# A change to a kernel

A Trainium2 kernel in Tile. Each change is traced through the code before it is run; then its result is given, and at the end why.

## The inputs

From the reference program:

~~~python
kernel_name = 'mk_conv_preact_d2_conv_nhwc32_4b165c'
def setup_inputs(seed: int = 0):
    np.random.seed(seed)
    _w = jnp.asarray
    def _rec_inputs():
        import jax
        import jax.numpy as jnp
        _gk = jax.random.key(seed)
        x = -0.0002928 + 1 * jax.random.normal(jax.random.fold_in(_gk, 1), (16, 256, 32, 32), jnp.float32)
        return x
    x = _rec_inputs()
    def _L0_conv_setup():
        import jax, jax.numpy as jnp
        import numpy as np
        B, C, W, H = (16, 256, 32, 32)
        HEADS = 4
        key = jax.random.key(seed)
        ks = jax.random.split(key, 9)
        d = C // HEADS
        return {'x': jax.random.normal(ks[0], (B, C, W, H), jnp.float32), 'Wq': jax.random.normal(ks[1], (C, C), jnp.float32) * 0.05, 'bq': jax.random.normal(ks[2], (C,), jnp.float32) * 0.05, 'Wk': jax.random.normal(ks[3], (C, C), jnp.float32) * 0.05, 'bk': jax.random.normal(ks[4], (C,), jnp.float32) * 0.05, 'Wv': jax.random.normal(ks[5], (C, C), jnp.float32) * 0.05, 'bv': jax.random.normal(ks[6], (C,), jnp.float32) * 0.05, 'rel_h': jax.random.normal(ks[7], (1, HEADS, d, 1, H), jnp.float32), 'rel_w': jax.random.normal(ks[8], (1, HEADS, d, W, 1), jnp.float32)}
    _L0_conv_all = _L0_conv_setup()
    _L0_conv_in = {k: v for k, v in _L0_conv_all.items() if k in ('Wq', 'bq', 'Wk', 'bk', 'Wv', 'bv', 'rel_h', 'rel_w', )}
    del _L0_conv_all
    def _L1_conv_setup():
        import jax, jax.numpy as jnp
        import numpy as np
        B, C, W, H = (16, 256, 32, 32)
        HEADS = 4
        key = jax.random.key(seed)
        ks = jax.random.split(key, 9)
        d = C // HEADS
        return {'x': jax.random.normal(ks[0], (B, C, W, H), jnp.float32), 'Wq': jax.random.normal(ks[1], (C, C), jnp.float32) * 0.05, 'bq': jax.random.normal(ks[2], (C,), jnp.float32) * 0.05, 'Wk': jax.random.normal(ks[3], (C, C), jnp.float32) * 0.05, 'bk': jax.random.normal(ks[4], (C,), jnp.float32) * 0.05, 'Wv': jax.random.normal(ks[5], (C, C), jnp.float32) * 0.05, 'bv': jax.random.normal(ks[6], (C,), jnp.float32) * 0.05, 'rel_h': jax.random.normal(ks[7], (1, HEADS, d, 1, H), jnp.float32), 'rel_w': jax.random.normal(ks[8], (1, HEADS, d, W, 1), jnp.float32)}
    _L1_conv_all = _L1_conv_setup()
    _L1_conv_in = {k: v for k, v in _L1_conv_all.items() if k in ('Wq', 'bq', 'Wk', 'bk', 'Wv', 'bv', 'rel_h', 'rel_w', )}
    del _L1_conv_all
    return {
        "x": x,
        "L0_conv_Wq": _L0_conv_in["Wq"],
        "L0_conv_bq": _L0_conv_in["bq"],
        "L0_conv_Wk": _L0_conv_in["Wk"],
        "L0_conv_bk": _L0_conv_in["bk"],
        "L0_conv_Wv": _L0_conv_in["Wv"],
        "L0_conv_bv": _L0_conv_in["bv"],
        "L0_conv_rel_h": _L0_conv_in["rel_h"],
        "L0_conv_rel_w": _L0_conv_in["rel_w"],
        "L1_conv_Wq": _L1_conv_in["Wq"],
        "L1_conv_bq": _L1_conv_in["bq"],
        "L1_conv_Wk": _L1_conv_in["Wk"],
        "L1_conv_bk": _L1_conv_in["bk"],
        "L1_conv_Wv": _L1_conv_in["Wv"],
        "L1_conv_bv": _L1_conv_in["bv"],
        "L1_conv_rel_h": _L1_conv_in["rel_h"],
        "L1_conv_rel_w": _L1_conv_in["rel_w"],
    }
~~~

## The kernel

This version passes the check below.

~~~python
from contextlib import ExitStack
from itertools import chain
import concourse.bass as bass
import concourse.tile as tile
from concourse import mybir
from concourse.masks import make_identity
from concourse._compat import with_exitstack
F32 = mybir.dt.float32
F32R = mybir.dt.float32r
I32 = mybir.dt.int32
AF = mybir.ActivationFunctionType
ALU = mybir.AluOpType
AX = mybir.AxisListType
SYNC = mybir.DependencyInfo(mybir.DependencyClass.Sync, mybir.DependencyReason.DATA)
P = 128
HALF = 512
G = 16
EPS = 1e-5
SHIFT = 36.0
DEN_LO = 1e-22
DEN_HI = 1e24
class Shape:
    def __init__(self, x, layers):
        self.B, self.C, self.W, self.H = x.shape
        self.N = self.W * self.H
        self.NL = len(layers)
        self.HEADS = layers[0]["rel_h"].shape[1]
        self.D = self.C // self.HEADS
        self.CC = self.C // P
        self.NT = self.N // P
        self.NH = self.N // HALF
        self.GT = self.H // G
        self.COUNT = self.C * self.W * self.GT
        assert (self.D, self.CC, self.NT, self.NH, self.NL) == (64, 2, 8, 2, 2)
def flat(ap):
    return ap.rearrange("p w h -> p (w h)")
def rows(t, h):
    return t.rearrange("p c (w h) -> p (c w) h", h=h)
@with_exitstack
def fast_path(ctx, tc, sh, x, layers, out, W, den_all, token):
    nc = tc.nc
    B, C, H, N, CC, NT, NH, D, GT = (
        sh.B, sh.C, sh.H, sh.N, sh.CC, sh.NT, sh.NH, sh.D, sh.GT
    )
    NL = sh.NL
    Q = NT // 2
    XH = HALF // H
    xpool = ctx.enter_context(tc.tile_pool(name="xpool", bufs=5))
    gnpool = ctx.enter_context(tc.tile_pool(name="gnpool", bufs=2))
    small = ctx.enter_context(tc.tile_pool(name="small", bufs=2))
    kqpool = ctx.enter_context(tc.tile_pool(name="kqpool", bufs=2))
    vpool = ctx.enter_context(tc.tile_pool(name="vpool", bufs=2))
    ppool = ctx.enter_context(tc.tile_pool(name="ppool", bufs=12))
    apool = ctx.enter_context(tc.tile_pool(name="apool", bufs=3))
    fpool = ctx.enter_context(tc.tile_pool(name="fpool", bufs=2))
    opool = ctx.enter_context(tc.tile_pool(name="opool", bufs=2))
    dpool = ctx.enter_context(tc.tile_pool(name="dpool", bufs=2, space=bass.MemoryType.DRAM))
    ps_s = ctx.enter_context(tc.tile_pool(name="ps_s", bufs=1, space=bass.MemoryType.PSUM))
    xt = {}
    def load_x(b):
        xt[b] = xpool.tile([P, CC, N], F32, tag="x", name=f"x_{b}")
        for cc in range(CC):
            nc.sync.dma_start(xt[b][:, cc, :], flat(x[b, cc * P : (cc + 1) * P]))
    def load_raw(name, parts):
        raw = ppool.tile([P, 2, HALF], F32, tag="p", name=name)
        for a, (l, part) in enumerate(parts):
            nc.sync.dma_start(
                raw[:, a, :].rearrange("p (oc c) -> p oc c", c=C),
                layers[l][part].rearrange("(oc p) c -> p oc c", p=P),
            )
        return raw, parts
    def transposed(tag, raw, parts):
        ps = psum2(tag, raw.name + "_t")
        for a in range(2):
            for cc in range(CC):
                for oc in range(CC):
                    nc.tensor.transpose(
                        ps[:, a, cc * C + oc * P : cc * C + (oc + 1) * P],
                        raw[:, a, oc * C + cc * P : oc * C + (cc + 1) * P],
                        W.ident,
                    )
        for a, (l, part) in enumerate(parts):
            w = {"Wq": W.wq, "Wk": W.wk, "Wv": W.wv}[part][l]
            nc.scalar.copy(w.rearrange("p a c -> p (a c)"), ps[:, a, :])
    units = [(b, 0) for b in range(3)]
    for b in range(3, B):
        units += [(b - 3, 1), (b, 0)]
    units += [(b, 1) for b in range(B - 3, B)]
    NU = len(units)
    ks, qs, abt, vts, xns = {}, {}, {}, {}, {}
    def psum2(tag, name):
        return ps_s.tile([P, 2, HALF], F32, tag=tag, name=name)
    QUARTERS = slice(0, D), slice(D, P)
    LO, HI = QUARTERS
    BANKS = ((LO, 0), (HI, 1)), ((LO, 1), (HI, 0))
    def stretches(products):
        done = []
        def word():
            if len(done) == 1:
                done.append(nc.gpsimd.memset(token, 0.0).ins)
                tc.add_manual_dep(done[1], done[0].name, SYNC, reason="first stretch done")
        def of(t):
            if t == 1:
                word()
            for ins in products(t):
                if t == 0:
                    done[:] = [ins.ins]
                elif len(done) == 2:
                    tc.add_manual_dep(ins.ins, done.pop().name, SYNC, reason="second stretch")
        of.word = word
        return of
    reds, negs, sums, rss = {}, {}, {}, {}
    def grouped(t, g):
        return t.rearrange("p c (w g t) -> p g (c w) t", g=G, t=GT)[:, g]
    def of_group(u, g, func, into, **bias):
        junk = small.tile([P, CC * sh.W, GT], F32, tag="junk", name=f"junk_{u}_{g}")
        nc.scalar.activation(
            junk, grouped(xt[units[u][0]], g), func, accum_out=into[:, g : g + 1], **bias
        )
    def norm_sums(u, gs):
        if u not in reds:
            reds[u] = small.tile([P, G], F32, tag="red", name=f"red_{u}")
        for g in gs:
            of_group(u, g, AF.Identity, reds[u])
    def zeroed(tag, name):
        pm = psum2(tag, name)[:, 0, :G]
        nc.vector.memset(pm, 0.0)
        return pm
    def mean_of_rows(pm, red):
        def products(t):
            for c in QUARTERS:
                yield nc.tensor.matmul(
                    pm[c, :], W.avg[QUARTERS[t], :D], red[QUARTERS[t], :],
                    start=False, stop=True, skip_group_check=True,
                )
        return stretches(products)
    def norm_mean(u, pm):
        def out_of_psum():
            negs[u] = small.tile([P, G], F32, tag="neg", name=f"neg_{u}")
            nc.scalar.mul(negs[u], pm, -1.0)
            sums[u] = small.tile([P, G], F32, tag="sum", name=f"sum_{u}")
        return mean_of_rows(pm, reds.pop(u)), out_of_psum
    def norm_squares(u, gs):
        for g in gs:
            of_group(u, g, AF.Square, sums[u], bias=negs[u][:, g : g + 1])
    def norm_var(u, pm):
        def out_of_psum():
            var = small.tile([P, G], F32, tag="var", name=f"var_{u}")
            nc.scalar.activation(var, pm, AF.Identity, bias=W.eps)
            rstd = small.tile([P, G], F32, tag="rstd", name=f"rstd_{u}")
            nc.gpsimd.tensor_tensor(rstd, var, W.mhalf[:, :G], ALU.pow)
            shift = small.tile([P, G], F32, tag="nshift", name=f"nshift_{u}")
            nc.gpsimd.tensor_tensor(shift, negs.pop(u), rstd, ALU.mult)
            rss[u] = (rstd, shift)
            xns[u] = gnpool.tile([P, CC, N], F32, tag="gn", name=f"xn_{u}")
        return mean_of_rows(pm, sums.pop(u)), out_of_psum
    def norm_apply(u, gs):
        rstd, shift = rss[u]
        for g in gs:
            nc.scalar.activation(
                grouped(xns[u], g),
                grouped(xt[units[u][0]], g),
                AF.Identity,
                bias=shift[:, g : g + 1],
                scale=rstd[:, g : g + 1],
            )
    def project(u, pr, which, pk):
        l = units[u][1]
        w, bias = (W.wk, W.bk) if which == "k" else (W.wq, W.bq)
        def products(t):
            for cc in range(CC):
                for rs, nh in BANKS[t]:
                    for h, c in enumerate(QUARTERS):
                        c0 = pr * P + h * D
                        yield nc.tensor.matmul(
                            pk[c, nh, :],
                            w[l][rs, cc, c0 : c0 + D],
                            xns[u][rs, cc, nh * HALF : (nh + 1) * HALF],
                            start=(t == 0 and cc == 0),
                            stop=(t == 1 and cc == CC - 1),
                            skip_group_check=True,
                        )
        def out_of_psum():
            t = kqpool.tile([P, N], F32, tag=which, name=f"{which}_{u}_{pr}")
            nc.scalar.activation(
                t.rearrange("p (a n) -> p a n", a=NH), pk, AF.Identity, bias=bias[l][:, pr : pr + 1]
            )
            (ks if which == "k" else qs)[u, pr] = t
        return stretches(products), out_of_psum
    def values(u, g, pv):
        l = units[u][1]
        if g == 0:
            vts[u] = vpool.tile([P, NT, C], F32, tag="v", name=f"v_{u}")
        pv = pv.rearrange("p a (b c) -> p a b c", c=C)
        def products(t):
            for i in range(2):
                for cc in range(CC):
                    for rs, a in BANKS[t]:
                        for x, c in enumerate(QUARTERS):
                            j0 = (4 * g + 2 * a + i) * P + x * D
                            yield nc.tensor.matmul(
                                pv[c, a, i, :],
                                xns[u][rs, cc, j0 : j0 + D],
                                W.wv[l][rs, cc, :],
                                start=(t == 0 and cc == 0 and i == 0),
                                stop=(t == 1 and cc == CC - 1 and i == 1),
                                skip_group_check=True,
                            )
        def out_of_psum():
            nc.scalar.copy(
                vts[u][:, 4 * g : 4 * g + 4, :].rearrange("p (a b) c -> p a b c", a=2), pv
            )
        return stretches(products), out_of_psum
    def positions(u, pr, pa):
        l = units[u][1]
        pa = pa.rearrange("p h (e r) -> p h e r", r=D)
        def products(t):
            if t == 1:
                return
            for j in range(NT):
                for rs, h in BANKS[0]:
                    for x, c in enumerate(QUARTERS):
                        j0 = j * P + x * D
                        yield nc.tensor.matmul(
                            pa[c, h, j, :],
                            qs[u, pr][rs, j0 : j0 + D],
                            W.rel[l][rs, pr, :],
                            start=(j == 0),
                            stop=(j == NT - 1),
                            skip_group_check=True,
                        )
        def out_of_psum():
            abt[u, pr] = kqpool.tile([P, 2, NT, D], F32, tag="abt", name=f"abt_{u}_{pr}")
            nc.scalar.copy(abt[u, pr], pa)
        return stretches(products), out_of_psum
    seeds, probs, accs, outs = {}, {}, {}, {}
    def seed(blk, j, tag):
        u, pr, half = blk
        ps = psum2(tag, f"ps_{u}_{pr}_{half}_{j}")
        ab = abt[u, pr][:, :, j, :]
        nc.vector.tensor_tensor(
            ps.rearrange("p h (w y) -> p h w y", y=H),
            ab[:, :, :H].unsqueeze(2).to_broadcast([P, 2, XH, H]),
            ab[:, :, H + half * XH : H + (half + 1) * XH]
            .unsqueeze(3)
            .to_broadcast([P, 2, XH, H]),
            ALU.add,
        )
        seeds[blk, j] = ps
    def scores(blk, j):
        u, pr, half = blk
        ps = seeds.pop((blk, j))
        for h, hs in enumerate(QUARTERS):
            for x, c in enumerate(QUARTERS):
                j0 = j * P + x * D
                nc.tensor.matmul(
                    ps[c, h, :],
                    ks[u, pr][hs, j0 : j0 + D],
                    qs[u, pr][hs, half * HALF : (half + 1) * HALF],
                    start=False,
                    stop=True,
                    skip_group_check=True,
                )
        p = ppool.tile([P, 2, HALF], F32, tag="p", name=f"p_{u}_{pr}_{half}_{j}")
        nc.scalar.activation(p, ps, AF.Exp, bias=W.shift)
        probs[blk, j] = p
    def add_up(blk, j):
        u, pr, half = blk
        if j == 0:
            return
        if j == 1:
            accs[blk] = apool.tile([P, 2, HALF], F32, tag="acc", name=f"acc_{u}_{pr}_{half}")
            nc.vector.tensor_tensor(accs[blk], probs[blk, 0], probs[blk, 1], ALU.add)
        else:
            nc.vector.tensor_tensor(accs[blk], accs[blk], probs[blk, j], ALU.add)
    QUART = HALF // 2
    def attend(blk, po):
        u, pr, half = blk
        def products(t):
            for j in range(NT):
                p = probs[blk, j]
                for rs, a in BANKS[t]:
                    for h, c in enumerate(QUARTERS):
                        c0 = pr * P + h * D
                        yield nc.tensor.matmul(
                            po[c, a, :QUART],
                            vts[u][rs, j, c0 : c0 + D],
                            p[rs, h, a * QUART : (a + 1) * QUART],
                            start=(t == 0 and j == 0),
                            stop=(t == 1 and j == NT - 1),
                            skip_group_check=True,
                        )
        return stretches(products)
    index, rdens = {}, {}
    def sums_of_p(two, po):
        R = P // 4
        for a in range(2):
            for x, blk in enumerate(two):
                for h in range(2):
                    r0 = (2 * x + h) * R
                    nc.tensor.matmul(
                        po[r0 : r0 + R, a, QUART:],
                        W.ones[:, :R],
                        accs[blk][:, h, a * QUART : (a + 1) * QUART],
                        start=True, stop=True, tile_position=(0, r0), skip_group_check=True,
                    )
    def take_out(blk, po):
        u, pr, half = blk
        if half == 0:
            outs[u, pr] = opool.tile([P, 3, HALF], F32, tag="od", name=f"od_{u}_{pr}")
            nc.scalar.copy(
                outs[u, pr][:, 0, :].rearrange("p (a n) -> p a n", a=2), po[:, :, :QUART]
            )
            return
        od = outs[u, pr]
        nc.scalar.copy(
            od[:, 1:3, :].rearrange("p z (a n) -> p z a n", a=2),
            po.rearrange("p a (z n) -> p z a n", z=2),
        )
        R = P // 4
        n = index[blk]
        for x in range(2):
            for h in range(2):
                r0 = (2 * x + h) * R
                nc.sync.dma_start(
                    den_all[h * D : (h + 1) * D, n - 1 + x, :], od[r0 : r0 + 1, 2, :]
                )
    def reciprocals(u, pr):
        n = index[u, pr, 0]
        r8 = fpool.tile([P, 2, 8], F32, tag="r8", name=f"r8_{u}_{pr}")
        nc.vector.reciprocal(r8, den_all[:, n : n + 2, :])
        rd = dpool.tile([2, 2, HALF], F32, tag="rd", name=f"rd_{u}_{pr}")
        for x in range(2):
            nc.sync.dma_start(rd[:, x, :].rearrange("h (a b) -> h a b", b=8), r8[:, x, :])
        rdens[u, pr] = opool.tile([P, 2, HALF], F32, tag="rden", name=f"rden_{u}_{pr}")
        for h in range(2):
            nc.sync.dma_start(
                rdens[u, pr][h * D : (h + 1) * D],
                rd[h : h + 1].to_broadcast([D, 2, HALF]),
            )
    def finish(u, pr):
        b, l = units[u]
        xs = xt[b][:, pr, :]
        o = outs.pop((u, pr))[:, 0:2, :].rearrange("p a n -> p (a n)")
        rden = rdens.pop((u, pr)).rearrange("p a n -> p (a n)")
        nc.vector.tensor_tensor(o, o, rden, ALU.mult)
        nc.vector.scalar_tensor_tensor(xs, o, W.bv[l][:, pr : pr + 1], xs, ALU.add, ALU.add)
        if l == NL - 1:
            nc.sync.dma_start(flat(out[b, pr * P : (pr + 1) * P]), xs)
    blocks = [(u, pr, half) for u in range(NU) for pr in range(CC) for half in range(NH)]
    for n, blk in enumerate(blocks):
        index[blk] = n
    BPU = CC * NH
    ring = ["b", "c", "a", "d"]
    def nothing(*_):
        return None
    def prepare(u, b):
        x, y = ring[3], ring[2]
        if b == 0:
            return (
                values(u, 1, psum2(x, f"pv_{u}_1")),
                project(u, 1, "q", psum2(y, f"pq_{u}_1")),
            )
        if b == 1:
            return (
                project(u, 1, "k", psum2(x, f"pk_{u}_1")),
                positions(u, 1, psum2(y, f"pa_{u}_1")),
            )
        u += 1
        if u == NU:
            return (nothing, nothing), (nothing, nothing)
        if b == 2:
            return (
                project(u, 0, "q", psum2(x, f"pq_{u}_0")),
                project(u, 0, "k", psum2(y, f"pk_{u}_0")),
            )
        return (
            values(u, 0, psum2(x, f"pv_{u}_0")),
            positions(u, 0, psum2(y, f"pa_{u}_0")),
        )
    def block(n):
        blk = blocks[n]
        u, b = divmod(n, BPU)
        half = blk[2]
        before = blocks[n - 2][:2] if half == 0 and n > 0 else None
        after = blocks[n + 1] if n + 1 < len(blocks) else None
        one, two = u + 1 < NU, u + 2 < NU
        pieces = u + 1 < NU or b < 2
        f0, f1, f2, f3 = ring
        if half == 1:
            add_up(blocks[n - 1], 7)
        for j in range(1, 4):
            scores(blk, j)
        if b == 2 and u + 3 < NU and units[u + 3][0] not in xt:
            load_x(units[u + 3][0])
        (first, first_out), (second, second_out) = prepare(u, b)
        first(0)
        if b == 0 and one:
            norm_apply(u + 1, range(0, 1))
        if b == 1 and two:
            norm_sums(u + 2, range(9, 11))
        seed(blk, 4, f1)
        scores(blk, 4)
        add_up(blk, 1)
        if half == 0:
            if before:
                reciprocals(*before)
            add_up(blk, 2)
        if b == 0 and one:
            norm_apply(u + 1, range(1, 5))
        if b == 1 and two:
            norm_sums(u + 2, range(11, 12))
        if b == 2 and two:
            norm_squares(u + 2, range(0, 5))
        second(0)
        if half == 1:
            second_out()
        first(1)
        first_out()
        seed(blk, 5, f0)
        scores(blk, 5)
        if half == 0:
            add_up(blk, 3)
            second(1)
            second_out()
        seed(blk, 6, f1)
        scores(blk, 6)
        if pieces and half == 0:
            ring[2:] = f3, f2
        seed(blk, 7, ring[2])
        scores(blk, 7)
        if half == 1:
            add_up(blk, 2)
            add_up(blk, 3)
        add_up(blk, 4)
        if after:
            seed(after, 0, f0)
        if before:
            finish(*before)
        if b == 0 and one:
            norm_apply(u + 1, range(5, 9))
        if b == 0 and two:
            norm_sums(u + 2, range(0, 2))
        if b == 1 and two:
            norm_sums(u + 2, range(12, G))
        if b == 1 and one:
            norm_apply(u + 1, range(9, 11))
        if b == 2 and two:
            norm_squares(u + 2, range(5, 11))
        po = psum2(ring[3], f"po_{n}")
        values_of_p = attend(blk, po)
        values_of_p(0)
        if two and half == 1:
            mean, mean_out = (norm_mean if b == 1 else norm_var)(u + 2, zeroed(f1, f"pm_{n}"))
            mean(0)
        if after:
            scores(after, 0)
        if two and half == 1:
            mean(1)
            values_of_p.word()
            mean_out()
        add_up(blk, 5)
        if half == 1:
            add_up(blk, 6)
            add_up(blk, 7)
        if after:
            for j in range(1, 4):
                seed(after, j, ring[j % 3])
        if half == 0:
            add_up(blk, 6)
        if b == 0 and two:
            norm_sums(u + 2, range(2, 9))
        if b == 1 and one:
            norm_apply(u + 1, range(11, G))
        if b == 2 and two:
            norm_squares(u + 2, range(11, G))
        values_of_p(1)
        if half == 1:
            sums_of_p(blocks[n - 1 : n + 1], po)
        take_out(blk, po)
    load_x(0)
    raw0 = load_raw("raw0", [(0, "Wq"), (0, "Wk")])
    W.load_rest(nc.scalar, 0)
    raw1 = load_raw("raw1", [(0, "Wv"), (1, "Wv")])
    load_x(1)
    raw2 = load_raw("raw2", [(1, "Wq"), (1, "Wk")])
    load_x(2)
    W.load_rest(nc.sync, 1)
    def by_group(t, g0=0, g1=G):
        return t.rearrange("p c (w g t) -> p (c w) g t", g=G, t=GT)[:, :, g0:g1, :]
    def spread(t, g0=0, g1=G):
        return (
            t[:, g0:g1].unsqueeze(1).unsqueeze(3).to_broadcast([P, CC * sh.W, g1 - g0, GT])
        )
    def reduced(u):
        red = small.tile([P, CC, G], F32, tag="first_red", name=f"first_red_{u}")
        for cc in range(CC):
            nc.vector.tensor_reduce(
                red[:, cc, :],
                xt[units[u][0]][:, cc, :].rearrange("p (w g t) -> p g w t", g=G, t=GT),
                AX.XY,
                ALU.add,
            )
        return red
    def first_mean(u, pm, red):
        for cc in range(CC):
            nc.tensor.matmul(pm, W.avg, red[:, cc, :], start=(cc == 0), stop=(cc == CC - 1))
        negs[u] = small.tile([P, G], F32, tag="neg", name=f"neg_{u}")
        nc.scalar.mul(negs[u], pm, -1.0)
        sums[u] = small.tile([P, G], F32, tag="sum", name=f"sum_{u}")
        xns[u] = gnpool.tile([P, CC, N], F32, tag="gn", name=f"xn_{u}")
    def centred(u, g0, g1):
        nc.vector.tensor_tensor(
            by_group(xns[u], g0, g1),
            by_group(xt[units[u][0]], g0, g1),
            spread(negs[u], g0, g1),
            ALU.add,
        )
    def first_var(u, pm, red):
        nc.tensor.matmul(pm, W.avg, red, start=True, stop=True)
        var = small.tile([P, G], F32, tag="var", name=f"var_{u}")
        nc.vector.tensor_scalar(var, pm, EPS, None, ALU.add)
        rstd = small.tile([P, G], F32, tag="rstd", name=f"rstd_{u}")
        nc.gpsimd.tensor_tensor(rstd, var, W.mhalf[:, :G], ALU.pow)
        shift = small.tile([P, G], F32, tag="nshift", name=f"nshift_{u}")
        nc.gpsimd.tensor_tensor(shift, negs[u], rstd, ALU.mult)
        rss[u] = (rstd, shift)
    G1, G2 = G // 2 + 1, G // 4 + 1
    transposed("a", *raw0)
    transposed("b", *raw1)
    pm0 = psum2("c", "pm_0")
    first_mean(0, pm0[:, 0, :G], reduced(0))
    norm_squares(0, range(G1))
    centred(0, G1, G)
    sq = ppool.tile([P, 2, HALF], F32, tag="p", name="first_sq_0")
    sq = sq.rearrange("p a n -> p (a n)")[:, : CC * sh.W * (G - G1) * GT].rearrange(
        "p (w g t) -> p w g t", g=G - G1, t=GT
    )
    nc.vector.tensor_tensor(sq, by_group(xns[0], G1), by_group(xns[0], G1), ALU.mult)
    nc.vector.tensor_reduce(
        sums[0][:, G1:], sq.rearrange("p w g t -> p g w t"), AX.XY, ALU.add
    )
    first_var(0, pm0[:, 1, :G], sums.pop(0))
    transposed("a", *raw2)
    pm1 = psum2("d", "pm_1")
    first_mean(1, pm1[:, 0, :G], reduced(1))
    centred(0, G2, G1)
    norm_apply(0, range(G2))
    nc.vector.tensor_tensor(
        by_group(xns[0], G2), by_group(xns[0], G2), spread(rss[0][0], G2), ALU.mult
    )
    (q, q_out), (k, k_out) = (
        project(0, 0, which, psum2(tag, f"p{which}_0_0")) for which, tag in (("q", "b"), ("k", "c"))
    )
    q(0)
    k(0)
    q(1)
    q_out()
    k(1)
    k_out()
    centred(1, 0, G)
    red = small.tile([P, CC, G], F32, tag="first_red", name="first_sums_1")
    for cc in range(CC):
        sq = ppool.tile([P, 2, HALF], F32, tag="p", name=f"first_sq_1{cc}")
        sq = sq.rearrange("p a n -> p (a n)")
        nc.vector.tensor_tensor(sq, xns[1][:, cc, :], xns[1][:, cc, :], ALU.mult)
        nc.vector.tensor_reduce(
            red[:, cc, :], sq.rearrange("p (w g t) -> p g w t", g=G, t=GT), AX.XY, ALU.add
        )
    nc.vector.tensor_tensor(sums[1], red[:, 0, :], red[:, 1, :], ALU.add)
    ab, ab_out = positions(0, 0, psum2("a", "pa_0_0"))
    ab(0)
    ab_out()
    first_var(1, pm1[:, 1, :G], sums.pop(1))
    for j in range(3):
        seed(blocks[0], j, ring[j])
    v, v_out = values(0, 0, psum2("d", "pv_0_0"))
    v(0)
    scores(blocks[0], 0)
    v(1)
    v_out()
    seed(blocks[0], 3, ring[0])
    for n in range(len(blocks)):
        block(n)
    reciprocals(*blocks[-1][:2])
    finish(*blocks[-1][:2])
@with_exitstack
def general_path(ctx, tc, sh, x, layers, out, W):
    nc = tc.nc
    C, H, N, CC, NT, NH, D, GT, HEADS = (
        sh.C, sh.H, sh.N, sh.CC, sh.NT, sh.NH, sh.D, sh.GT, sh.HEADS
    )
    one = ctx.enter_context(tc.tile_pool(name="g_one", bufs=1))
    gn = ctx.enter_context(tc.tile_pool(name="g_gn", bufs=2))
    work = ctx.enter_context(tc.tile_pool(name="g_work", bufs=2))
    pp = ctx.enter_context(tc.tile_pool(name="g_p", bufs=5))
    ps2 = ctx.enter_context(tc.tile_pool(name="g_ps", bufs=2, space=bass.MemoryType.PSUM))
    ps1 = ctx.enter_context(tc.tile_pool(name="g_pt", bufs=2, space=bass.MemoryType.PSUM))
    pso = ctx.enter_context(tc.tile_pool(name="g_po", bufs=2, space=bass.MemoryType.PSUM))
    rel = []
    for l, lw in enumerate(layers):
        rel_l = one.tile([P, CC, N], F32, tag=f"rel{l}", name=f"g_rel{l}")
        for hd in range(HEADS):
            r0, pr = (hd % 2) * D, hd // 2
            rh = work.tile([P, H], F32, tag="rh", name=f"g_rh{l}{hd}")
            rw = work.tile([P, sh.W], F32, tag="rw", name=f"g_rw{l}{hd}")
            nc.sync.dma_start(rh[r0 : r0 + D], lw["rel_h"][0, hd].rearrange("d x y -> d (x y)"))
            nc.sync.dma_start(rw[r0 : r0 + D], lw["rel_w"][0, hd].rearrange("d x y -> d (x y)"))
            nc.vector.tensor_tensor(
                rel_l[r0 : r0 + D, pr, :].rearrange("p (w y) -> p w y", y=H),
                rh[r0 : r0 + D].unsqueeze(1).to_broadcast([D, sh.W, H]),
                rw[r0 : r0 + D].unsqueeze(2).to_broadcast([D, sh.W, H]),
                ALU.add,
            )
        rel.append(rel_l)
    def group_mean(src, name):
        red = work.tile([P, CC, G], F32, tag="red", name=f"g_red{name}")
        for cc in range(CC):
            nc.vector.tensor_reduce(
                red[:, cc, :],
                src[:, cc, :].rearrange("p (w g t) -> p g w t", g=G, t=GT),
                AX.XY,
                ALU.add,
            )
        pm = ps1.tile([P, HALF], F32, tag="t", name=f"g_pm{name}")
        for cc in range(CC):
            nc.tensor.matmul(
                pm[:, :G], W.avg, red[:, cc, :], start=(cc == 0), stop=(cc == CC - 1)
            )
        return pm[:, :G].unsqueeze(2).to_broadcast([P, G, GT])
    def per_column(t):
        return t.unsqueeze(1).to_broadcast([P, CC * sh.W, H])
    def layer(xb, l):
        pm = group_mean(xb, f"m{l}")
        mean = work.tile([P, H], F32, tag="mean", name=f"g_mean{l}")
        nc.vector.tensor_copy(mean.rearrange("p (g t) -> p g t", t=GT), pm)
        xc = gn.tile([P, CC, N], F32, tag="gn", name=f"g_xc{l}")
        nc.gpsimd.tensor_tensor(rows(xc, H), rows(xb, H), per_column(mean), ALU.subtract)
        sq = gn.tile([P, CC, N], F32, tag="gn", name=f"g_sq{l}")
        nc.gpsimd.tensor_tensor(sq, xc, xc, ALU.mult)
        pv = group_mean(sq, f"v{l}")
        var = work.tile([P, H], F32, tag="var", name=f"g_var{l}")
        nc.vector.tensor_scalar(
            var.rearrange("p (g t) -> p g t", t=GT), pv, EPS, None, ALU.add
        )
        rstd = work.tile([P, H], F32, tag="rstd", name=f"g_rstd{l}")
        nc.gpsimd.tensor_tensor(rstd, var, W.mhalf, ALU.pow)
        nc.gpsimd.tensor_tensor(rows(xc, H), rows(xc, H), per_column(rstd), ALU.mult)
        vt = one.tile([P, NT, C], F32, tag="v", name=f"g_v{l}")
        for t in range(NT):
            pt = ps1.tile([P, HALF], F32, tag="t", name=f"g_pv{l}{t}")
            for cc in range(CC):
                nc.tensor.matmul(
                    pt[:, :C],
                    xc[:, cc, t * P : (t + 1) * P],
                    W.wv[l][:, cc, :],
                    start=(cc == 0),
                    stop=(cc == CC - 1),
                )
            nc.scalar.copy(vt[:, t, :], pt[:, :C])
        kq = {}
        for pr in range(CC):
            for which, w, bias in (("k", W.wk, W.bk), ("q", W.wq, W.bq)):
                pk = ps2.tile([P, NH, HALF], F32, tag="s", name=f"g_p{which}{l}{pr}")
                for nh in range(NH):
                    for cc in range(CC):
                        nc.tensor.matmul(
                            pk[:, nh, :],
                            w[l][:, cc, pr * P : (pr + 1) * P],
                            xc[:, cc, nh * HALF : (nh + 1) * HALF],
                            start=(cc == 0),
                            stop=(cc == CC - 1),
                        )
                t = one.tile([P, N], F32, tag=f"{which}{pr}", name=f"g_{which}{l}{pr}")
                nc.scalar.activation(
                    t.rearrange("p (a n) -> p a n", a=NH),
                    pk,
                    AF.Identity,
                    bias=bias[l][:, pr : pr + 1],
                )
                kq[which, pr] = t
        for hd in range(HEADS):
            for half in range(NH):
                block(xb, l, hd, half, kq, vt)
    def block(xb, l, hd, half, kq, vt):
        r0, pr = (hd % 2) * D, hd // 2
        rs = slice(r0, r0 + D)
        name = f"{l}_{hd}_{half}"
        ps_ = []
        for s in range(HALF // P):
            i0 = half * HALF + s * P
            ps = ps2.tile([P, NH, HALF], F32, tag="s", name=f"g_ps{name}_{s}")
            for nh in range(NH):
                jc = slice(nh * HALF, (nh + 1) * HALF)
                nc.tensor.matmul(
                    ps[:, nh, :], kq["q", pr][rs, i0 : i0 + P], kq["k", pr][rs, jc],
                    start=True, stop=False,
                )
                nc.tensor.matmul(
                    ps[:, nh, :], rel[l][rs, pr, i0 : i0 + P], kq["q", pr][rs, jc],
                    start=False, stop=True,
                )
            nmax = work.tile([P, 1], F32, tag="nmax", name=f"g_nmax{name}_{s}")
            nc.vector.tensor_reduce(nmax, ps, AX.XY, ALU.max, negate=True)
            p = pp.tile([P, N], F32, tag="p", name=f"g_p{name}_{s}")
            den = work.tile([P, 1], F32, tag="den", name=f"g_den{name}_{s}")
            nc.scalar.activation(
                p.rearrange("p (a n) -> p a n", a=NH), ps, AF.Exp, bias=nmax, accum_out=den
            )
            rden = work.tile([P, 1], F32, tag="rden", name=f"g_rden{name}_{s}")
            nc.vector.reciprocal(rden, den)
            nc.vector.tensor_scalar(p, p, rden, None, ALU.mult)
            ps_.append(p)
        po = pso.tile([P, HALF], F32, tag="o", name=f"g_po{name}")
        for j in range(NT):
            pt = ps1.tile([P, HALF], F32, tag="t", name=f"g_pt{name}_{j}")
            for s, p in enumerate(ps_):
                nc.tensor.transpose(
                    pt[:, s * P : (s + 1) * P], p[:, j * P : (j + 1) * P], W.ident
                )
            at = work.tile([P, HALF], F32, tag="at", name=f"g_at{name}_{j}")
            nc.vector.tensor_copy(at, pt)
            nc.tensor.matmul(
                po,
                vt[:, j, pr * P : (pr + 1) * P],
                at,
                start=(j == 0),
                stop=(j == NT - 1),
            )
        xs = xb[rs, pr, half * HALF : (half + 1) * HALF]
        nc.vector.scalar_tensor_tensor(
            xs, po[rs, :], W.bv[l][rs, pr : pr + 1], xs, ALU.add, ALU.add
        )
    with tc.For_i(0, sh.B, 1) as b:
        xb = one.tile([P, CC, N], F32, tag="x", name="g_x")
        for cc in range(CC):
            nc.sync.dma_start(
                xb[:, cc, :],
                x[bass.ds(b, 1), cc * P : (cc + 1) * P].rearrange("o p w h -> p (o w h)"),
            )
        for l in range(sh.NL):
            layer(xb, l)
        for cc in range(CC):
            nc.sync.dma_start(
                out[bass.ds(b, 1), cc * P : (cc + 1) * P].rearrange("o p w h -> p (o w h)"),
                xb[:, cc, :],
            )
class Weights:
    def __init__(self, tc, sh, layers, const):
        nc = tc.nc
        self.sh, self.layers = sh, layers
        def new(name, shape):
            return const.tile(shape, F32, tag=name, name=name)
        self.ident = new("ident", [P, P])
        make_identity(nc, self.ident)
        self.avg, self.ones = new("avg", [P, P]), new("ones", [P, P])
        self.mhalf, self.shift, self.eps = new("mhalf", [P, sh.H]), new("shift", [P, 1]), new("eps", [P, 1])
        for t, v in (
            (self.avg, 1.0 / sh.COUNT),
            (self.ones, 1.0),
            (self.mhalf, -0.5),
            (self.shift, -SHIFT),
            (self.eps, EPS),
        ):
            nc.vector.memset(t, v)
        both = range(len(layers))
        self.wq, self.wk, self.wv = (
            [new(f"{n}{l}", [P, sh.CC, sh.C]) for l in both] for n in ("Wq", "Wk", "Wv")
        )
        self.bq, self.bk, self.bv = (
            [new(f"{n}{l}", [P, sh.CC]) for l in both] for n in ("bq", "bk", "bv")
        )
        self.rel = [new(f"rel{l}", [P, sh.CC, sh.D]) for l in both]
    def load_rest(self, queue, l):
        lw, D, H = self.layers[l], self.sh.D, self.sh.H
        for hd in range(self.sh.HEADS):
            r0, pr = (hd % 2) * D, hd // 2
            for c0, part in ((0, "rel_h"), (H, "rel_w")):
                queue.dma_start(
                    self.rel[l][r0 : r0 + D, pr, c0 : c0 + H],
                    lw[part][0, hd].rearrange("d x y -> d (x y)"),
                )
            if hd == 0:
                for name in ("bq", "bk", "bv"):
                    queue.dma_start(
                        getattr(self, name)[l], lw[name].rearrange("(cc p) -> p cc", p=P)
                    )
@with_exitstack
def kernel_body(
    ctx: ExitStack,
    tc: tile.TileContext,
    x: bass.AP,
    layers: list,
    out: bass.AP,
):
    nc = tc.nc
    sh = Shape(x, layers)
    const = ctx.enter_context(tc.tile_pool(name="const", bufs=1))
    nblk = sh.NL * sh.B * sh.CC * sh.NH
    den_all = const.tile([P, nblk, 8], F32, tag="den_all", name="den_all")
    token = const.tile([1, 1], F32, tag="token", name="token")
    with tc.manual_schedule():
        W = Weights(tc, sh, layers, const)
        fast_path(tc, sh, x, layers, out, W, den_all, token)
    with ExitStack() as s:
        pool = s.enter_context(tc.tile_pool(name="chk", bufs=1))
        psum = s.enter_context(
            tc.tile_pool(name="chk_ps", bufs=1, space=bass.MemoryType.PSUM)
        )
        flatden = den_all.rearrange("p n e -> p (n e)")
        low = pool.tile([P, nblk * 8], F32, tag="low", name="low")
        nc.vector.tensor_scalar(low, flatden, DEN_LO, None, ALU.is_ge)
        good = pool.tile([P, nblk * 8], F32, tag="good", name="good")
        nc.vector.scalar_tensor_tensor(good, flatden, DEN_HI, low, ALU.is_le, ALU.mult)
        cnt = pool.tile([P, 1], F32, tag="cnt", name="cnt")
        nc.vector.tensor_reduce(cnt, good, AX.X, ALU.min)
        pc = psum.tile([P, 1], F32, tag="pc", name="pc")
        nc.tensor.matmul(pc[0:1, :], cnt, W.ones[:, 0:1], start=True, stop=True)
        flag = const.tile([1, 1], I32, tag="flag", name="flag")
        nc.vector.tensor_copy(flag, pc[0:1, :])
    ok = nc.values_load(flag[0:1, 0:1], min_val=0, max_val=P)
    with tc.If(ok < P):
        general_path(tc, sh, x, layers, out, W)
_PARTS = ["Wq", "bq", "Wk", "bk", "Wv", "bv", "rel_h", "rel_w"]
def kernel(**inputs):
    import numpy as _np
    import concourse.bacc as _bacc
    import concourse.tile as _tile
    from concourse import mybir as _mybir
    from concourse.bass_utils import run_bass_kernel_spmd as _run
    nc = _bacc.Bacc("TRN2", target_bir_lowering=False, num_devices=1)
    arrays = {}
    def given(name):
        a = _np.ascontiguousarray(inputs[name])
        arrays[f"in_{name}_dram"] = a
        return nc.dram_tensor(
            f"in_{name}_dram", a.shape, _mybir.dt.from_np(a.dtype), kind="ExternalInput"
        ).ap()
    x = given("x")
    layers = [{p: given(f"L{i}_conv_{p}") for p in _PARTS} for i in range(2)]
    out = nc.dram_tensor("out_0_dram", x.shape, _mybir.dt.float32, kind="ExternalOutput").ap()
    with _tile.TileContext(nc) as tc:
        kernel_body(tc, x, layers, out)
    r = _run(nc, [arrays], core_ids=[0])
    return r.results[0]["out_0_dram"]
~~~

## The check

Each version is built for the chip and then run in the instruction-level simulator with its race detector on. The run must end, and the outputs must be finite and agree with the reference within bounds. A version can fail by a data race, a semaphore race, a deadlock, NaN or inf, wrong values, a read of memory that it has not written, or a refusal by the build. The simulator fills memory that was never written with NaN and refuses most reads of bytes that still belong to an earlier tile. Tile gives a tile its slot at its first write; tiles of one tag take their slots in the order in which the code first writes them, while other ready work may be reordered; a deadlock over slots is found when the kernel is built.

## Change 1, to the kernel above

~~~diff
--- before.py
+++ after.py
@@ -37,7 +37,7 @@
 def rows(t, h):
     return t.rearrange("p c (w h) -> p (c w) h", h=h)
 @with_exitstack
-def fast_path(ctx, tc, sh, x, layers, out, W, den_all, token):
+def fast_path(ctx, tc, sh, x, layers, out, W, den_all, token, good, flag):
     nc = tc.nc
     B, C, H, N, CC, NT, NH, D, GT = (
         sh.B, sh.C, sh.H, sh.N, sh.CC, sh.NT, sh.NH, sh.D, sh.GT
@@ -247,20 +247,36 @@
             ALU.add,
         )
         seeds[blk, j] = ps
-    def scores(blk, j):
+    wide = {}
+    def widen(u, pr):
+        r = W.rel[units[u][1]][:, pr, :]
+        t = gnpool.tile([P, CC, N], F32, tag="gn", name=f"wide_{u}_{pr}")[:, 0, :]
+        nc.vector.tensor_tensor(
+            t.rearrange("p (w y) -> p w y", y=H),
+            r[:, :H].unsqueeze(1).to_broadcast([P, sh.W, H]),
+            r[:, H:].unsqueeze(2).to_broadcast([P, sh.W, H]),
+            ALU.add,
+        )
+        wide[u, pr] = t
+    def scores(blk, j, tag=None):
         u, pr, half = blk
-        ps = seeds.pop((blk, j))
-        for h, hs in enumerate(QUARTERS):
-            for x, c in enumerate(QUARTERS):
+        ps = psum2(tag, f"ps_{u}_{pr}_{half}_{j}") if tag else seeds.pop((blk, j))
+        columns = slice(half * HALF, (half + 1) * HALF)
+        for x, c in enumerate(QUARTERS):
+            for h, hs in enumerate(QUARTERS):
                 j0 = j * P + x * D
-                nc.tensor.matmul(
-                    ps[c, h, :],
-                    ks[u, pr][hs, j0 : j0 + D],
-                    qs[u, pr][hs, half * HALF : (half + 1) * HALF],
-                    start=False,
-                    stop=True,
-                    skip_group_check=True,
-                )
+                terms = [(ks[u, pr], qs[u, pr])]
+                if tag:
+                    terms = [(qs[u, pr], wide[u, pr])] + terms
+                for i, (a, b) in enumerate(terms):
+                    nc.tensor.matmul(
+                        ps[c, h, :],
+                        a[hs, j0 : j0 + D],
+                        b[hs, columns],
+                        start=bool(tag) and i == 0,
+                        stop=i == len(terms) - 1,
+                        skip_group_check=True,
+                    )
         p = ppool.tile([P, 2, HALF], F32, tag="p", name=f"p_{u}_{pr}_{half}_{j}")
         nc.scalar.activation(p, ps, AF.Exp, bias=W.shift)
         probs[blk, j] = p
@@ -317,26 +333,27 @@
             od[:, 1:3, :].rearrange("p z (a n) -> p z a n", a=2),
             po.rearrange("p a (z n) -> p z a n", z=2),
         )
+        keep_sums(od, index[blk] - 1, 2)
+    def keep_sums(od, n, count):
         R = P // 4
-        n = index[blk]
-        for x in range(2):
+        for x in range(count):
             for h in range(2):
                 r0 = (2 * x + h) * R
                 nc.sync.dma_start(
-                    den_all[h * D : (h + 1) * D, n - 1 + x, :], od[r0 : r0 + 1, 2, :]
+                    den_all[h * D : (h + 1) * D, n + x, :], od[r0 : r0 + 1, 2, :]
                 )
-    def reciprocals(u, pr):
+    def reciprocals(u, pr, count=2):
         n = index[u, pr, 0]
         r8 = fpool.tile([P, 2, 8], F32, tag="r8", name=f"r8_{u}_{pr}")
-        nc.vector.reciprocal(r8, den_all[:, n : n + 2, :])
+        nc.vector.reciprocal(r8[:, :count, :], den_all[:, n : n + count, :])
         rd = dpool.tile([2, 2, HALF], F32, tag="rd", name=f"rd_{u}_{pr}")
-        for x in range(2):
+        for x in range(count):
             nc.sync.dma_start(rd[:, x, :].rearrange("h (a b) -> h a b", b=8), r8[:, x, :])
         rdens[u, pr] = opool.tile([P, 2, HALF], F32, tag="rden", name=f"rden_{u}_{pr}")
         for h in range(2):
             nc.sync.dma_start(
-                rdens[u, pr][h * D : (h + 1) * D],
-                rd[h : h + 1].to_broadcast([D, 2, HALF]),
+                rdens[u, pr][h * D : (h + 1) * D, :count, :],
+                rd[h : h + 1, :count, :].to_broadcast([D, count, HALF]),
             )
     def finish(u, pr):
         b, l = units[u]
@@ -347,10 +364,39 @@
         nc.vector.scalar_tensor_tensor(xs, o, W.bv[l][:, pr : pr + 1], xs, ALU.add, ALU.add)
         if l == NL - 1:
             nc.sync.dma_start(flat(out[b, pr * P : (pr + 1) * P]), xs)
+    def finish_half(u, pr, half, o, rden):
+        b, l = units[u]
+        columns = slice(half * HALF, (half + 1) * HALF)
+        xs = xt[b][:, pr, columns]
+        y = outs[u, pr][:, half, :]
+        nc.vector.tensor_tensor(y, o, rden, ALU.mult)
+        nc.vector.scalar_tensor_tensor(xs, y, W.bv[l][:, pr : pr + 1], xs, ALU.add, ALU.add)
+        nc.sync.dma_start(flat(out[b, pr * P : (pr + 1) * P])[:, columns], xs)
+    def in_range(den, i):
+        t = small.tile([P, den.shape[-1]], F32, tag=f"range{i}", name=f"range{i}")
+        nc.vector.tensor_scalar(t, den, DEN_LO, None, ALU.is_ge)
+        nc.vector.scalar_tensor_tensor(t, den, DEN_HI, t, ALU.is_le, ALU.mult)
+        nc.vector.tensor_reduce(good[:, i : i + 1], t, AX.X, ALU.min)
+    def sums_on_rows(acc, pd):
+        for h, c in enumerate(QUARTERS):
+            nc.tensor.matmul(
+                pd[c, 0, :], W.ones[:, :D], acc[:, h, :],
+                start=True, stop=True, skip_group_check=True,
+            )
+    def sums_on_columns(acc, pd):
+        for h in range(2):
+            for e in range(HALF // P):
+                nc.tensor.matmul(
+                    pd[:, 1, 4 * h + e : 4 * h + e + 1],
+                    acc[:, h, e * P : (e + 1) * P],
+                    W.ones[:, :1],
+                    start=True, stop=True, skip_group_check=True,
+                )
     blocks = [(u, pr, half) for u in range(NU) for pr in range(CC) for half in range(NH)]
     for n, blk in enumerate(blocks):
         index[blk] = n
     BPU = CC * NH
+    pos = {}
     ring = ["b", "c", "a", "d"]
     def nothing(*_):
         return None
@@ -386,7 +432,11 @@
         after = blocks[n + 1] if n + 1 < len(blocks) else None
         one, two = u + 1 < NU, u + 2 < NU
         pieces = u + 1 < NU or b < 2
+        if u + 1 == NU and b == 1:
+            widen(u, 1)
         f0, f1, f2, f3 = ring
+        if not pieces:
+            return block_without_pieces(n, half)
         if half == 1:
             add_up(blocks[n - 1], 7)
         for j in range(1, 4):
@@ -425,7 +475,7 @@
             second_out()
         seed(blk, 6, f1)
         scores(blk, 6)
-        if pieces and half == 0:
+        if half == 0:
             ring[2:] = f3, f2
         seed(blk, 7, ring[2])
         scores(blk, 7)
@@ -478,6 +528,64 @@
         if half == 1:
             sums_of_p(blocks[n - 1 : n + 1], po)
         take_out(blk, po)
+    flatden = den_all.rearrange("p n e -> p (n e)")
+    def block_without_pieces(n, half):
+        blk = blocks[n]
+        u, pr, _ = blk
+        f0, f1, f2, f3 = ring
+        if half == 1:
+            add_up(blocks[n - 1], 7)
+        for j in range(1, 4):
+            scores(blk, j)
+        if half == 1:
+            po = pos[n - 1]
+            sums_of_p(blocks[n - 1 : n], po)
+            nc.scalar.copy(
+                outs[u, pr][:, 2, :].rearrange("p (a n) -> p a n", a=2), po[:, :, QUART:]
+            )
+            keep_sums(outs[u, pr], n - 1, 1)
+        add_up(blk, 1)
+        seed(blk, 7, f2)
+        add_up(blk, 2)
+        reciprocals(*(blocks[n - 2][:2] if half == 0 else (u, pr, 1)))
+        add_up(blk, 3)
+        for j, tag in ((4, f1), (5, f0), (6, f1)):
+            scores(blk, j, tag)
+        scores(blk, 7)
+        add_up(blk, 4)
+        if half == 0:
+            seed(blocks[n + 1], 0, f0)
+            finish(*blocks[n - 2][:2])
+            in_range(flatden[:, : 8 * (n - 2)], 0)
+        po = pos[n] = psum2(f3, f"po_{n}")
+        values_of_p = attend(blk, po)
+        values_of_p(0)
+        if half == 0:
+            scores(blocks[n + 1], 0)
+        for j in (5, 6):
+            add_up(blk, j)
+        if half == 0:
+            for j in range(1, 4):
+                seed(blocks[n + 1], j, ring[j % 3])
+            values_of_p(1)
+            take_out(blk, po)
+            return
+        add_up(blk, 7)
+        acc = accs.pop(blk)
+        pd = psum2(f0, "pd")
+        sums_on_rows(acc, pd)
+        values_of_p(1)
+        sums_on_columns(acc, pd)
+        finish_half(u, pr, 0, outs[u, pr][:, 0, :], rdens[u, pr][:, 0, :])
+        rden = rdens[u, pr][:, 1, :]
+        nc.vector.reciprocal(rden, pd[:, 0, :])
+        finish_half(u, pr, 1, po[:, :, :QUART], rden)
+        in_range(flatden[:, 8 * (n - 3) : 8 * n], 1)
+        in_range(pd[:, 1, :8], 2)
+        nc.vector.tensor_reduce(good[:, 3:4], good[:, 0:3], AX.X, ALU.min)
+        pc = psum2(f1, "pc")[0:1, 0, 0:1]
+        nc.tensor.matmul(pc, good[:, 3:4], W.ones[:, 0:1], start=True, stop=True)
+        nc.vector.tensor_copy(flag, pc)
     load_x(0)
     raw0 = load_raw("raw0", [(0, "Wq"), (0, "Wk")])
     W.load_rest(nc.scalar, 0)
@@ -582,8 +690,6 @@
     seed(blocks[0], 3, ring[0])
     for n in range(len(blocks)):
         block(n)
-    reciprocals(*blocks[-1][:2])
-    finish(*blocks[-1][:2])
 @with_exitstack
 def general_path(ctx, tc, sh, x, layers, out, W):
     nc = tc.nc
@@ -799,25 +905,11 @@
     nblk = sh.NL * sh.B * sh.CC * sh.NH
     den_all = const.tile([P, nblk, 8], F32, tag="den_all", name="den_all")
     token = const.tile([1, 1], F32, tag="token", name="token")
+    good = const.tile([P, 4], F32, tag="good", name="good")
+    flag = const.tile([1, 1], I32, tag="flag", name="flag")
     with tc.manual_schedule():
         W = Weights(tc, sh, layers, const)
-        fast_path(tc, sh, x, layers, out, W, den_all, token)
-    with ExitStack() as s:
-        pool = s.enter_context(tc.tile_pool(name="chk", bufs=1))
-        psum = s.enter_context(
-            tc.tile_pool(name="chk_ps", bufs=1, space=bass.MemoryType.PSUM)
-        )
-        flatden = den_all.rearrange("p n e -> p (n e)")
-        low = pool.tile([P, nblk * 8], F32, tag="low", name="low")
-        nc.vector.tensor_scalar(low, flatden, DEN_LO, None, ALU.is_ge)
-        good = pool.tile([P, nblk * 8], F32, tag="good", name="good")
-        nc.vector.scalar_tensor_tensor(good, flatden, DEN_HI, low, ALU.is_le, ALU.mult)
-        cnt = pool.tile([P, 1], F32, tag="cnt", name="cnt")
-        nc.vector.tensor_reduce(cnt, good, AX.X, ALU.min)
-        pc = psum.tile([P, 1], F32, tag="pc", name="pc")
-        nc.tensor.matmul(pc[0:1, :], cnt, W.ones[:, 0:1], start=True, stop=True)
-        flag = const.tile([1, 1], I32, tag="flag", name="flag")
-        nc.vector.tensor_copy(flag, pc[0:1, :])
+        fast_path(tc, sh, x, layers, out, W, den_all, token, good, flag)
     ok = nc.values_load(flag[0:1, 0:1], min_val=0, max_val=P)
     with tc.If(ok < P):
         general_path(tc, sh, x, layers, out, W)
~~~

### Trace

1. The hunks, in order.
- `fast_path` gains `good` and `flag`.
- `widen`: new tile `wide`, tag "gn" in `gnpool` (bufs=2), one VectorE add from `W.rel`.
- `scores`: loops swapped (x outer, h inner); with `tag`, a fresh `psum2` tile and two matmuls per (x, h).
- `keep_sums` split out of `take_out`, with `count`.
- `reciprocals` takes `count`; slices `r8`, `rd`, `rdens`.
- New `finish_half`, `in_range` (tags range0 to range2 in `small`, bufs=2), `sums_on_rows`, `sums_on_columns`.
- `pos`; `widen(u, 1)` at the last unit, b == 1; early return when `pieces` is false; the ring swap loses `pieces`.
- `block_without_pieces` for the last two blocks; PSUM tags f0 to f3; tiles `pd`, `pc`.
- The trailing `reciprocals` and `finish` go.
- The `chk` pools go; `good` [P, 4] moves to `const`, where `flag` already was.

2. Counts. NU = 3 + 26 + 3 = 32, BPU = 4, 128 blocks. `pieces` is false only for u = 31, b = 2 and 3: n = 126 (pr 1, half 0) and n = 127 (pr 1, half 1). The swap line is now reached only with `pieces` true, so it behaves as before.

3. `widen(31, 1)` at n = 125. Does tag "gn" have a free slot? `xns[30]` is last read at n = 121 (`project(u, 1, "k")`). `xns[31]` is read until n = 125. `wide` takes the slot of `xns[30]`. Only `[:, 0, :]` is written and only that is read. Values: `wide[d, w*32+y] = rel_h[d, y] + rel_w[d, w]`. The seed for row j0, column (w, y) is `ab[y] + ab[H + w]` with ab = q^T rel. The new term `qs[hs, j0:j0+D]^T @ wide[hs, columns]` is the same sum.

4. `scores` with `tag`. `ps[c, h, :]` is bank h, partitions 0-63 or 64-127. The Trainium skill, PSUM page, states that the first matmul's flag clears the written-bits of the whole bank on the quadrants written. Each (c, h) is its own bank and quadrant pair: term 0 starts, term 1 adds. The same page warns that different row tiles must not write one bank together; row tile `hs` goes only to bank h, in either loop order. Tagged tiles are fully written by matmul, so later seeded tiles still find their bits set.

5. PSUM slots, one per tag. n = 126: seeds 1, 2, 3 sit in f1, f2, f0 and are consumed by `scores` 1 to 3. Then seed 7 on f2, scores 4, 5, 6 on f1, f0, f1, seed (127, 0) on f0, `po_126` on f3, seeds 1 to 3 on f1, f2, f0 after `scores(blocks[n + 1], 0)`. n = 127: `po_126` is held until the copy of `po[:, :, QUART:]`, which precedes `po_127` on f3. `pd` on f0 follows score 5, `pc` on f1 follows score 6. Every holder's last reader is written earlier in the code: no cycle.

6. `sums_of_p(blocks[126:127], po)`. With one block, x = 0 only: r0 = 0 and 32, so partitions 0-63 of `po[:, a, QUART:]` are written. The next line copies `po[:, :, QUART:]` over all 128 partitions. Who wrote partitions 64-127, columns 256-511, under the name `po_126`? `attend` writes `po[c, a, :QUART]` only. In the old code two blocks gave r0 = 0, 32, 64, 96 and covered every partition. Now those bytes, in both banks, were last written by an earlier tile of tag f3: `po_125`, whose `sums_of_p` filled them. The ring is not swapped at n = 125 (half 1) or later, so `po_125` and `po_126` share the slot. The copy reads bytes that still belong to `po_125`. The simulator refuses this read, on every schedule. `keep_sums` uses only rows 0 and 32, but the read itself covers all rows.

7. `keep_sums(od, 126, 1)` writes `den_all[0:64, 126]` and `den_all[64:128, 126]` from rows 0 and 32. `reciprocals(31, 1, 1)` reads `den_all[:, 126:127]`, and writes and reads index 0 of `r8`, `rd`, `rdens` only. `den_all[:, 127]` is never written; `in_range` reads columns [0, 992) and [992, 1016), blocks 0 to 126. All are written first.

8. Tags "od" and "rden", bufs=2. `od_31_1` is first written at the end of n = 126, after `finish(31, 0)`; `rden_31_1` takes the slot of `rden_30_1`, finished at n = 124. Tags "acc" and "p" see at most what the old order held: `accs[126]` lives to `sums_of_p` at n = 127 beside `accs[127]`, 2 of 3 slots.

9. `pd`. `sums_on_rows` fills bank 0 fully, head h on partitions c; both matmuls use full 128 rows. `sums_on_columns` writes columns 0 to 7 of bank 1, each with `start=True`; nothing accumulates and clearing bits leaves data. `pd[:, 1, :8]` is exactly that range. `reciprocal(rden, pd[:, 0, :])` writes `rdens[:, 1, :]` before its reader.

10. `finish_half(u, pr, 1, po[:, :, :QUART], rden)`. One PSUM input, as VectorE allows. `y` and `rden` are [128, 512], while `o` is [128, 2, 256] with a bank step. The element counts agree, 512 each, and the order a*256+n matches the columns. Does the builder accept differing shapes? The Trainium skill does not say, and the builder's check is not printed. A refusal here is possible, and it would precede any simulation.

11. SBUF per partition, in KiB. x 5×8 = 40, gn 16, k, q, abt 3×2×4 = 24, v 16, p 12×4 = 48, acc 12, od 12, rden 8: 176. `const`: ident, avg, ones 1.5, six weights 12, rel 1, `den_all` 4, small pieces under 1: about 19.5. `small` and `fpool` before: about 2.5. Sum about 198. New: range0 992×4 = 3968 bytes × 2 = 7936, range1 96 × 2, range2 32 × 2, `good` 16: about 8.2 KB. Total about 206 KiB. In bytes: 180224 + 18944 + 128 (mhalf) + about 400 (biases, scalars, `good`, `flag` with padding) + 1024 (junk) + 896 (seven G-wide tags) + 256 + 128 + 8192 = about 210200. The Trainium skill, SBUF page, gives about 208 KiB usable, 212992 bytes. It fits by about 2.7 KB, depending on padding.

12. Removed `chk` block: no explicit waits went with it. `good[:, 0:3]` is written by three `in_range` calls before the min; `flag` is written before `values_load`.

13. Weighing. Step 6 is certain: the ScalarE copy at n = 127 reads partitions 64-127 of `po_126` that only an earlier tile wrote. Steps 10 and 11 are possible build refusals that would come earlier, but the printed lines do not establish them. The forecast is a refused read of another tile's bytes.

Verdict before the run: it reads memory that it has not written, or goes out of bounds (chance of passing: 6 in 100).

### Result

The version read memory that it had not written, or went out of bounds.

~~~text
RuntimeError: Attempt to read data for psum tensor po_126_29627 (id: 1465) accessed memory that's potentially conflicting with
  - po_125_29452 (line 92, id: 1456)
~~~

## Trying a fix

Step 6 found this. `po_126_29627` is the tile `po` that `nc.scalar.copy` reads at n = 127, and `po_125_29452` is the earlier holder of its slot. A repair must limit the copy to the 64 partitions that `sums_of_p` wrote, which include rows 0 and 32.

~~~diff
--- before.py
+++ after.py
@@ -542,5 +542,5 @@
             sums_of_p(blocks[n - 1 : n], po)
             nc.scalar.copy(
-                outs[u, pr][:, 2, :].rearrange("p (a n) -> p a n", a=2), po[:, :, QUART:]
+                outs[u, pr][:D, 2, :].rearrange("p (a n) -> p a n", a=2), po[:D, :, QUART:]
             )
             keep_sums(outs[u, pr], n - 1, 1)
~~~

With one block, `sums_of_p` writes partitions 0 to 63 in both banks, exactly what the copy now reads. `keep_sums` with count 1 takes only rows 0 and 32, and nothing later reads the other rows of `outs[31, 1][:, 2, :]`. No space or slot changes. The remaining risk lies in the code after this copy, which the stopped run may not have reached: `pd`, `finish_half` with its differing shapes, and `in_range`. Recounting finds their bytes written. Chance of passing: 88 in 100.

The patched version passed the check.

The pass confirms that the copy narrowed to `[:D]` is enough, and that the build and the simulator accept the tail after it; the patched version was not run on a chip. The patch cures the fault: it removes the read of rows that no one needs and adds no order. Narrowing the copy is not the only possible repair, as "must" before the run suggests: writing the other rows of `po_126` before the copy would also remove the fault. It gives up no part of the change, and the code shows no second copy of this kind to mend.

## Why change 1 failed

The rule is the simulator's, seen in the message: most reads of bytes that still belong to an earlier tile are refused, this ScalarE copy among them, whether or not the values are used. In the passing kernel, `take_out` copies all partitions too, protected by the two blocks in `sums_of_p(blocks[n - 1 : n + 1], po)`. By the code, the stale values of the failing version reach no output, so only the checker objects (not run on a chip).

The trace in hindsight. Step 6 decided it. One figure in step 11 is false, "seven G-wide tags": `red`, `neg`, `sum`, `var`, `rstd` and `nshift` make six, 768 bytes at two slots, with `first_red` counted apart as 256. Steps 10 and 11 left open an unprinted shape check and guessed padding. The run reached simulation, so the build accepted the [128, 2, 256] operand in `finish_half` and the space total; the patched version keeps both unchanged and passes.

To carry over. When a helper that fills a PSUM tile by partition ranges is called with fewer items than before, list the partitions it now writes and compare them with the range of the copy that follows; the simulator refuses the read even if the extra rows are never used.
